# A change to a kernel

A Trainium2 kernel in raw Bass. Each change is traced through the code before it is run; then its result is given, and at the end why.

## The inputs

From the reference program:

~~~python
kernel_name = 'mk_prb_d2_jaxref_r4_7cb4f4'
~~~

The reference program's inputs, by name, type and shape:

~~~text
L0_attn_input_sequence: float32 [2, 2048, 256]
L0_attn_steps_raw: float32 [64]
L0_attn_G_raw: float32 [64]
L0_attn_A_raw: float32 [64]
L0_attn_B_mat: float32 [64, 256, 2]
L0_attn_C_mat: float32 [256, 64, 2]
L0_attn_D_vec: float32 [256]
L0_ffn_weights: float32 [256, 256]
L0_ffn_scale: float32 [256]
L0_ffn_bias: float32 [256]
L1_attn_W_qkv: float32 [256, 768]
L1_attn_b_qkv: float32 [768]
L1_attn_W_out: float32 [256, 256]
L1_attn_b_out: float32 [256]
L1_ffn_ln1_w: float32 [256]
L1_ffn_ln2_w: float32 [256]
L1_ffn_wqkv: float32 [384, 256]
L1_ffn_wo: float32 [256, 256]
L1_ffn_gate_w: float32 [8, 256]
L1_ffn_w13: float32 [8, 1024, 256]
L1_ffn_w2: float32 [8, 256, 512]
~~~

## The kernel

This version passes the check below. Parts that the changes do not touch are left out, as marked.

~~~python
from contextlib import ExitStack
import concourse.bass as bass
from concourse import mybir
ALU = mybir.AluOpType
ACT = mybir.ActivationFunctionType
AX = mybir.AxisListType
F32 = mybir.dt.float32
BF16 = mybir.dt.bfloat16
ds = bass.ds
P = 128
B, L, D = 2, 2048, 256
TOK = B * L
KD = D // P
TPB = 4
BT = TPB * P
NBLK = TOK // BT
# ... lines 17 to 23 left out
HEADS, HD = 16, 16
# ... lines 25 to 27 left out
KV = 4
VW = 32
AUG = 15
# ... lines 31 to 36 left out
NE, FFN = 8, 512
FT = FFN // P
SCALE = HD ** -0.5
class Chain:
    def __init__(self, eng, sem):
        self.eng, self.sem, self.start, self.n = eng, sem, 0, 0
    def did(self, ins):
        ins.then_inc(self.sem, 1)
        self.n += 1
    def settle(self):
        self.eng.wait_ge(self.sem, self.start + self.n)
    def enter(self, i, per):
        self.first, self.per = self.start + self.n, per
        self.start, self.n = i * per + self.first, 0
    def leave(self, times):
        assert self.n == self.per, (self.n, self.per)
        self.start, self.n = self.first + times * self.per, 0
def front(nc, A, M):
    with ExitStack() as ctx:
        def sb(name, shape, dt=F32):
            return ctx.enter_context(nc.sbuf_tensor(name, shape, dt))
        def sem(name):
            return nc.alloc_semaphore(name)
        x_in = [sb(f"f_x{s}", [P, TPB, D]) for s in range(2)]
# ... lines 61 to 65 left out
        rs = sb("f_rs", [P, TPB])
# ... lines 67 to 72 left out
        ident, xnT, f1, f2, pw = M["ident"], M["xnT"], M["f1"], M["f2"], M["pw"]
        s_const, s_const2 = sem("front_consts_loaded"), sem("front_params_loaded")
        s_x = [sem(f"front_x_loaded{s}") for s in range(2)]
# ... lines 76 to 79 left out
        s_dve, s_exp, s_arg, s_tanh, s_cf = (sem("front_dve"), sem("front_exp"), sem("front_tanh_arg"),
                                             sem("front_tanh"), sem("front_coefs"))
        AHEAD = 2 * KD
        x_d = A["x"].rearrange("b (n p) d -> p (b n) d", p=P)
        block = ctx.enter_context(nc.Block())
        @block.sync
        def _(sp):
            for c, name in enumerate(("steps", "G", "A")):
                for half in range(2):
                    sp.dma_start(par[64 * half:64 * half + 64, c:c + 1],
                                 A[name].rearrange("(p a) -> p a", a=1)).then_inc(s_const2, 16)
            with sp.Fori(0, NBLK // 2) as ip:
                for s in range(2):
                    sp.wait_ge(s_xfree, ip * 2 + (s + 1))
                    sp.dma_start(x_in[s][:, :, :], x_d[:, ds((ip * 2 + s) * TPB, TPB), :]).then_inc(s_x[s], 16)
        @block.gpsimd
        def _(pool):
            pool.dma_start(ident[:, :], A["c_ident"]).then_inc(s_const, 16)
            pool.dma_start(b_mat[:, :, :], A["b_mat"].rearrange("(k p) m -> p k m", p=P)).then_inc(s_const, 16)
        C = {n: cf[:, i:i + 1] for i, n in enumerate(
# ... lines 100 to 148 left out
            ch.did(v.tensor_scalar(C["A"], par[:, 2:3], 0.0, None, ALU.max))
# ... lines 150 to 155 left out
            ch.did(v.tensor_scalar(C["S"], C["sg"], 1.0, None, ALU.add))
# ... lines 157 to 223 left out
        def sb(name, shape, dt=F32):
            return ctx.enter_context(nc.sbuf_tensor(name, shape, dt))
# ... lines 226 to 228 left out
        s_dve = nc.alloc_semaphore("rec_dve")
        block = ctx.enter_context(nc.Block())
# ... lines 231 to 281 left out
def middle(nc, A, M):
    with ExitStack() as ctx:
        def sb(name, shape, dt=F32):
            return ctx.enter_context(nc.sbuf_tensor(name, shape, dt))
        def sem(name):
            return nc.alloc_semaphore(name)
        ps, ident, xnT, y = M["ps"], M["ident"], M["xnT"], M["f2"]
        x_in = [sb(f"m_x{s}", [P, TPB, D]) for s in range(2)]
# ... lines 290 to 296 left out
        hT = sb("m_hT", [P, KD, BT])
        sq = sb("m_sq", [P, TPB, D])
# ... lines 299 to 304 left out
        rs = sb("m_rs", [P, 2, TPB])
# ... lines 306 to 321 left out
        part = [sb(f"m_part{i}", [P, 3, BT], BF16) for i in range(2)]
        s_w = sem("mid_weights_loaded")
        s_wp = sem("mid_weights_prepared")
        s_x = [sem(f"mid_x_loaded{s}") for s in range(2)]
# ... lines 326 to 328 left out
        s_sq, s_h = sem("mid_squares_summed"), sem("mid_h_ready")
        s_xt, s_xT = sem("mid_xn_transposed"), sem("mid_xT_ready")
        s_ht, s_hT = sem("mid_h_transposed"), sem("mid_hT_ready")
# ... lines 332 to 335 left out
        s_st = [sem(f"mid_rows_stored{s}") for s in range(2)]
# ... lines 337 to 339 left out
        s_dve, s_act, s_zero = sem("mid_dve"), sem("mid_act"), sem("mid_zeroed")
# ... lines 341 to 348 left out
        block = ctx.enter_context(nc.Block())
        @block.gpsimd
        def _(pool):
            nc.gpsimd.memset(va[:, :, :, :], 0.0)
            nc.gpsimd.memset(vb[:, :, :, :], 0.0).then_inc(s_zero, 1)
            pool.wait_ge(s_zero, 1)
            nc.gpsimd.memset(va[:, :, :, HD:HD + 1], 1.0)
            nc.gpsimd.memset(vb[:, :, :, HD:HD + 1], 1.0).then_inc(s_zero, 1)
            with pool.Fori(0, NBLK // 2) as ip:
                for s in range(2):
                    blk = ip * 2 + s
                    pool.wait_ge(s_x1, blk + 1)
                    pool.dma_start(x_in[s][:, :, :], x_d[:, ds(blk * TPB, TPB), :]).then_inc(s_x[s], 16)
# ... lines 362 to 475 left out
        def _(act):
# ... lines 477 to 479 left out
            with act.Fori(0, NBLK // 2) as ip:
                for s in range(2):
                    blk = ip * 2 + s
                    for k in range(KD):
                        act.wait_ge(s_f, blk * KD + (k + 1))
                        sc.activation(f[:, k, :], ps[2 + k][:, :], ACT.Identity, bias=cols[:, k, 2:3],
                                      scale=cols[:, k, 1:2]).then_inc(s_fs, 1)
# ... lines 487 to 505 left out
                    for m in range(4):
                        act.wait_ge(s_pr, blk * 13 + (m + 1))
                        act.wait_ge(s_r, blk * NS + (m + 1))
                        sc.activation(xf[(s * NS + m) % 2][:, :], ps[BANK[m]][:, :], ACT.Identity,
                                      bias=(baq[:, m:m + 1] if m < 2 else ba[:, m:m + 1]),
                                      scale=(SCALE if m < 2 else 1.0)).then_inc(s_pa, 1)
                        act.wait_ge(s_pa, blk * 4 + (m + 5))
                        parts(m)
                        if m == 1:
                            for k in range(KD):
                                act.wait_ge(s_ht, blk * KD + (k + 1))
                                sc.activation(hT[:, k, :], ps[2 + k][:, :], ACT.Copy,
                                              scale=cols[:, k, 3:4]).then_inc(s_hT, 1)
# ... lines 519 to 522 left out
        def _(dve):
# ... lines 524 to 535 left out
            with dve.Fori(0, NBLK // 2) as ip:
                b = ip // 2
                ch.enter(ip, 2 * (2 * KD + 2 * TPB + 2 + 3))
                for s in range(2):
# ... lines 540 to 603 left out
                    for m in range(4, NS):
# ... lines 605 to 607 left out
                        sc = SCALE if m < 6 else 1.0
# ... lines 609 to 649 left out
        for at, what in [t for t in todo if t[0] == u]:
# ... lines 651 to 668 left out
    for i, (what, _) in enumerate(out):
# ... lines 670 to 673 left out
def attention(nc, A, M):
    with ExitStack() as ctx:
        def sb(name, shape, dt=F32):
            return ctx.enter_context(nc.sbuf_tensor(name, shape, dt))
        def sem(name):
            return nc.alloc_semaphore(name)
        ps, ident = M["ps"], M["ident"]
# ... lines 681 to 697 left out
        ps_o, ps_t = ps[6], ps[7]
        ps_tb = ps_t.bitcast(BF16)
        turned = ps_t.rearrange("p (j h c) -> p j h c", j=4, h=GH)
        s_c, s_z = sem("att_consts_loaded"), sem("att_zeroed")
# ... lines 702 to 706 left out
        s_sc = sem("att_scored")
        s_ex = sem("att_exp_done")
        s_pv = sem("att_value_product")
        s_oe = sem("att_out_copied")
        s_tt = sem("att_turned")
# ... lines 712 to 718 stand in the diff
        USES = NQB + 1
# ... lines 720 to 722 left out
        def run(eng, step):
# ... lines 724 to 740 left out
        LAST_TURNS = {n: uses_in(WORK)[("turn", n)] for n in range(NQB)}
        block = ctx.enter_context(nc.Block())
        @block.sync
        def _(sp):
            def load(r, i):
# ... lines 746 to 752 left out
                for n in range(NPROD):
                    at = AUG + n * HD
# ... lines 755 to 760 left out
                if second:
                    sp.dma_start(q_op[o][0:AUG, :, :], A["c_qb"]).then_inc(s_q[o], 16)
                    sp.dma_start(k_op[o][0:AUG, 0, :], A["c_kb"]).then_inc(s_q[o], 16)
                    sp.dma_start(v_op[o][:, :, 0:VW],
                                 vb_d[:, ds(b * KT, KT), ds(g * VW, VW)]).then_inc(s_v[o], 16)
                else:
                    sp.dma_start(q_op[o][0:AUG, :, :], A["c_qa"][:, ds(g * GH, GH), :]).then_inc(s_q[o], 16)
                    sp.dma_start(k_op[o][0:AUG, :, :], A["c_ka"][:, ds(g * GH, GH), :]).then_inc(s_q[o], 16)
                    sp.dma_start(v_op[o][:, :, :],
                                 va_d[:, ds(b * KT, KT), ds(g * GH * VW, GH * VW)]).then_inc(s_v[o], 16)
            def rows(r, i, use):
                sp.wait_ge(s_te, use + 2)
                for c in range(3):
                    sp.dma_start(q_op[r % 3][MROW + c:MROW + c + 1, :, :].rearrange("o h (k p) -> o (h k) p", p=P),
                                 mrow[:, c, :]
                                 ).then_inc(s_mr[r % 3], 16)
            for o in range(2):
                sp.sem_inc(s_os[o], 16)
            for dst, src in ((identb, "c_identb"), (mask_q, "c_maskq"), (mask_k, "c_maskk")):
                sp.dma_start(dst[:, :], A[src]).then_inc(s_c, 16)
# ... lines 781 to 783 left out
            def step(r, i):
                t = r + i * 3
                if r + 2 < STEPS:
                    sp.wait_ge(s_pv, before(t, NSC) + NPB)
                    load(r + 2, i)
                tb = t - NGB if r >= NGB else t
                b, g = tb // NG, tb % NG
                ao = M["ao_d"][r // NGB].rearrange("(k p) c -> p k c", p=P)
                for (what, n), use in uses_in(work_of(r)).items():
                    if what == "rows":
                        rows(r + 1, i, uses_before(t) + use)
                    else:
                        sp.wait_ge(s_te, uses_before(t) + (use + 2))
                        sp.dma_start(ao[:, ds(b * KT + n * 4, 4), ds(g * (GH * HD), GH * HD)],
                                     o_row[n % 2][:, :, :]).then_inc(s_os[n % 2], 16)
            run(sp, step)
            for o in range(2):
                sp.wait_ge(s_os[o], STEPS * NQB // 2 * 16 + 16)
# ... lines 802 to 807 stand in the diff
            pe.sem_inc(s_pv, NPB)
            pe.wait_ge(s_c, 48)
            pe.wait_ge(s_z, 1)
# ... lines 811 to 824 left out
            def turn_rows(n_step, use):
                pe.wait_ge(s_mp, n_step + 1)
                pe.wait_ge(s_te, use + 1)
                for c in range(3):
                    ins = pe.transpose(ps_tb[:, c * P:(c + 1) * P], mpart[:, c, :], identb[:, :])
                ins.then_inc(s_tt, 1)
# ... lines 831 to 836 left out
            def step(r, i):
# ... lines 838 to 844 left out
                for what, n in work:
# ... lines 846 to 849 left out
                    elif what == "score":
# ... lines 851 to 853 left out
                        pe.wait_ge(s_ex, before(t, NSC) + (n + 1))
# ... lines 855 to 859 left out
                        ins.then_inc(s_sc, 1)
                    elif what == "value":
# ... lines 862 to 865 left out
                        pe.wait_ge(s_ex, before(t, NSC) + (n + 1 + SCORES_AHEAD))
# ... lines 867 to 878 left out
        def _(act):
            act.sem_inc(s_ex, SCORES_AHEAD)
            act.sem_inc(s_oe, 1)
            def step(r, i):
                t = r + i * 3
                for what, n in work_of(r):
# ... lines 885 to 891 left out
                    elif what == "value" and (n + 1 == NSC or tiles[n + 1][0] != tiles[n][0]):
                        qb = tiles[n][0]
                        act.wait_ge(s_pv, before(t, NSC) + (n + 1 + NPB))
                        at = (uses_before(t) + LAST_TURNS[qb - 2] if qb >= 2
                              else uses_before(t) - USES + LAST_TURNS[qb + 2])
                        act.wait_ge(s_tt, at + (1 + TURNS_AHEAD))
                        nc.scalar.activation(o_sb[qb % 2][:, :], ps_o[:, :], ACT.Copy).then_inc(s_oe, 1)
            run(act, step)
        @block.vector
        def _(dve):
            v = nc.vector
            ch = Chain(dve, s_dve)
            dve.sem_inc(s_md, MAXES_AHEAD)
            dve.sem_inc(s_te, 1)
            dve.wait_ge(s_z, 1)
# ... lines 907 to 912 left out
            def rows(t, use, link, settle):
# ... lines 914 to 926 left out
                v.tensor_tensor(mpart[:, 2, 0:n], mrest[:, :], mpart[:, 1, 0:n], ALU.subtract).then_inc(s_mp, 1)
# ... lines 928 to 935 left out
            def step(r, i):
# ... lines 937 to 954 left out
            for r0 in (0, NGB):
# ... lines 956 to 961 left out
                step(r0 + 7, 0)
def after(nc, A, M):
    with ExitStack() as ctx:
        def sb(name, shape, dt=F32):
# ... lines 966 to 973 stand in the diff
        aoT = [sb(f"p_aoT{a}", [P, KD, BT]) for a in range(2)]
        w = [sb(f"p_w{a}", [P, KD, D]) for a in range(2)]
# ... lines 976 to 991 stand in the diff
        s_pj, s_xp = sem("post_projected"), sem("post_residual_ready")
        s_sq, s_ms, s_sd = sem("post_squares_summed"), sem("post_mean_square"), sem("post_rms_ready")
# ... lines 994 to 1000 stand in the diff
        block = ctx.enter_context(nc.Block())
        @block.sync
        def _(sp):
# ... lines 1004 to 1014 stand in the diff
                    sp.wait_ge(s_xp, blk + 1)
                    for tile, d in zip((ao[0][s], ao[1][s], x1[s], xn[s]), rows):
                        sp.dma_start(tile[:, :, :], d[:, ds(blk * TPB, TPB), :]).then_inc(s_in[s], 16)
# ... lines 1018 to 1026 stand in the diff
                    blk = ip * 2 + s
                    pe.wait_ge(s_in[s], ip * 64 + 64)
# ... lines 1029 to 1042 left out
                    pe.wait_ge(s_h, blk + 1)
                    for k in range(KD):
                        for j in range(TPB):
                            ins = pe.transpose(ps[k][:, j * P:(j + 1) * P], h2[:, j, k * P:(k + 1) * P], ident[:, :])
# ... lines 1047 to 1053 stand in the diff
                    for j in range(TPB):
                        ins = pe.transpose(ps[3][:, j * P:(j + 1) * P], lgT[:, j * P:(j + 1) * P], ident[:, :])
                    ins.then_inc(s_lx, 1)
                    pe.wait_ge(s_lg, blk + 1)
# ... lines 1058 to 1064 stand in the diff
                    for a in range(2):
                        for k in range(KD):
                            act.wait_ge(s_at, blk * 4 + (2 * a + k + 1))
                            sc.activation(aoT[a][:, k, :], ps[2 * a + k][:, :], ACT.Copy).then_inc(s_aoT, 1)
                    act.wait_ge(s_xp, blk + 3)
                    for j in range(TPB):
                        ins = sc.activation(sq[:, j, :], xp[:, j, :], ACT.Square, accum_out=ms[:, j:j + 1])
                    ins.then_inc(s_sq, 1)
                    act.wait_ge(s_ms, blk + 1)
# ... lines 1074 to 1091 stand in the diff
                    blk = ip * 2 + s
                    dve.wait_ge(s_in[s], ip * 64 + 64)
# ... lines 1094 to 1107 left out
                    v.tensor_tensor(res[:, ds(blk * TPB, TPB), :], r[:, :, :], xp[:, :, :], ALU.add).then_inc(s_xp, 1)
                    dve.wait_ge(s_sq, blk + 1)
                    v.tensor_scalar(msv[:, :], ms[:, :], 1.0 / D, LN_EPS, ALU.mult, ALU.add).then_inc(s_ms, 1)
# ... lines 1111 to 1131 stand in the diff
            step(v.tensor_tensor(pr[:, :, :], ex[:, :, :], wide(rsm), ALU.mult))
            ranks = rank[:, :].unsqueeze(1).to_broadcast([P, NT, NE])
            def first_of_largest(m, one, p):
                step(v.tensor_reduce(m[:, :], p[:, :, :], AX.X, ALU.max))
                step(v.tensor_tensor(eq[:, :, :], p[:, :, :], wide(m), ALU.is_equal))
# ... lines 1137 to 1247 stand in the diff
            return nc.dram_tensor(name, shape, dt).ap()
        M = {"x1_d": dram("x1_rows", (TOK, D)), "xn_d": dram("xn_rows", (TOK, D)),
# ... lines 1250 to 1255 stand in the diff
        M["ident"] = ctx.enter_context(nc.sbuf_tensor("ident", [P, P], F32))
        with ExitStack() as first:
            def sb(name, shape, dt=F32):
                return first.enter_context(nc.sbuf_tensor(name, shape, dt))
# ... lines 1260 to 1266 left out
        if stage == 1:
            s_o = nc.alloc_semaphore("dbg")
            with nc.Block() as block:
                @block.sync
                def _(sp):
                    sp.dma_start(out, M["x1_d"]).then_inc(s_o, 16)
                    sp.wait_ge(s_o, 16)
            return
        attention(nc, A, M)
        if stage == 2:
            s_o = nc.alloc_semaphore("dbg")
            with nc.Block() as block:
                @block.sync
                def _(sp):
                    sp.dma_start(out[0:2048], M["ao_d"][0][2048:]).then_inc(s_o, 16)
# ... lines 1282 to 1297 stand in the diff
    inv = (1.0 / 10000.0 ** (np.arange(0, HD, 2, dtype=np.float32) / np.float32(HD))).astype(np.float32)
    ang = (np.arange(L, dtype=np.float32)[:, None] * inv[None, :]).astype(np.float32)
    emb = np.concatenate([ang, ang], axis=1).T
    sign = np.where(np.arange(HD) < HD // 2, -1.0, 1.0).astype(np.float32)[:, None]
# ... lines 1302 to 1307 left out
    pos = np.arange(L)
# ... lines 1309 to 1322 left out
def kernel(**inputs):
# ... lines 1324 to 1345 left out
    feed, A = {}, {}
    for name, a in arrays.items():
        a = _np.ascontiguousarray(a)
        feed[f"in_{name}"] = a
        A[name] = nc.dram_tensor(f"in_{name}", a.shape, _mybir.dt.from_np(a.dtype), kind="ExternalInput").ap()
# ... lines 1351 to 1354 left out
~~~

## The check

Each version is built for the chip and then run in the instruction-level simulator with its race detector on. The run must end, and the outputs must be finite and agree with the reference within bounds. A version can fail by a data race, a semaphore race, a deadlock, NaN or inf, wrong values, a read of memory that it has not written, or a refusal by the build. The simulator fills memory that was never written with NaN and refuses most reads of bytes that still belong to an earlier tile.

## Change 1, to the kernel above

~~~diff
--- before.py
+++ after.py
@@ -712,7 +712,8 @@
         s_te = sem("att_turned_taken")
         s_mp = sem("att_max_parts_ready")
         s_os = [sem(f"att_rows_stored{i}") for i in range(2)]
-        s_dve = sem("att_dve")
+        s_dve, s_zs = sem("att_dve"), sem("att_zeros_stored")
+        zeros = sb("a_zeros", [P, 4, D])
         MAXES_AHEAD, SCORES_AHEAD, TURNS_AHEAD = 2, 2, NQB + 1
         tiles, maxes = score_tiles(), max_tiles()
         NSC, NMX = len(tiles), len(maxes)
@@ -802,6 +803,12 @@
         @block.gpsimd
         def _(pool):
             nc.gpsimd.memset(mpart[:, :, :], 0.0).then_inc(s_z, 1)
+            nc.gpsimd.memset(zeros[:, :, :], 0.0).then_inc(s_z, 1)
+            pool.wait_ge(s_z, 2)
+            hs = M["hs_d"].rearrange("(n p) d -> p n d", p=P)
+            for n in range(0, NTILES, 4):
+                pool.dma_start(hs[:, n:n + 4, :], zeros[:, :, :]).then_inc(s_zs, 16)
+            pool.wait_ge(s_zs, NTILES // 4 * 16)
         @block.tensor
         def _(pe):
             pe.sem_inc(s_tt, TURNS_AHEAD)
@@ -966,8 +973,7 @@
             return ctx.enter_context(nc.sbuf_tensor(name, shape, dt))
         def sem(name):
             return nc.alloc_semaphore(name)
-        ps, ident, res, h2T, wts = M["ps"], M["ident"], M["res"], M["h2T"], M["wts"]
-        NT = TOK // P
+        ps, ident, res, h2r, lg = M["ps"], M["ident"], M["res"], M["h2_rows"], M["logits"]
         ao = [[sb(f"p_ao{a}{s}", [P, TPB, D]) for s in range(2)] for a in range(2)]
         x1 = [sb(f"p_x1{s}", [P, TPB, D]) for s in range(2)]
         xn = [sb(f"p_xn{s}", [P, TPB, D]) for s in range(2)]
@@ -976,16 +982,13 @@
         bo = sb("p_bo", [P, D])
         xp = sb("p_xp", [P, TPB, D])
         r = sb("p_r", [P, TPB, D])
-        sq = sb("p_sq", [P, TPB, D])
+        sq = sb("p_sq", [P, TPB, D], BF16)
         h2 = sb("p_h2", [P, TPB, D])
+        h2T = sb("p_h2T", [P, KD, BT])
         ms, msv, sd, rs = (sb(f"p_{n}", [P, TPB]) for n in ("ms", "msv", "sd", "rs"))
-        ln2 = sb("p_ln2", [P, KD])
+        ln2 = sb("p_ln2", [P, D])
         gate = sb("p_gate", [P, KD, NE])
         lgT = sb("p_lgT", [P, BT])
-        lg = sb("p_lg", [P, NT, NE])
-        rank = sb("p_rank", [P, NE])
-        ex, pr, eq, one1, one2, p2 = (sb(f"p_{n}", [P, NT, NE]) for n in ("ex", "pr", "eq", "one1", "one2", "p2"))
-        m1, m2, rk, sm, rsm = (sb(f"p_{n}", [P, NT]) for n in ("m1", "m2", "rk", "sm", "rsm"))
         s_w, s_z = sem("post_weights_loaded"), sem("post_zeroed")
         s_in = [sem(f"post_rows_loaded{s}") for s in range(2)]
         s_at, s_aoT = sem("post_attention_turned"), sem("post_aoT_ready")
@@ -994,7 +997,7 @@
         s_h, s_ht, s_hT = sem("post_h_ready"), sem("post_h_turned"), sem("post_hT_ready")
         s_lt, s_lc, s_lx, s_lg = (sem("post_logits_transposed"), sem("post_logits_copied"),
                                   sem("post_logits_turned"), sem("post_logits_ready"))
-        s_arg, s_ex = sem("post_exp_argument"), sem("post_exp")
+        s_hk = sem("post_h_kept")
         s_dve = sem("post_dve")
         rows = [M["ao_d"][0], M["ao_d"][1], M["x1_d"], M["xn_d"]]
         rows = [d.rearrange("(n p) d -> p n d", p=P) for d in rows]
@@ -1004,11 +1007,10 @@
             for dst, src in ((w[0][:, :, :], A["w_out"].rearrange("(k p) m -> p k m", p=P)),
                              (w[1][:, :, :], A["wo"].rearrange("(k p) m -> p k m", p=P)),
                              (gate[:, :, :], A["gate"].rearrange("(k p) m -> p k m", p=P)),
-                             (ln2[:, :], A["ln2"].rearrange("(k p) -> p k", p=P)),
-                             (bo[:, :], A["b_out"].partition_broadcast(P)),
-                             (rank[:, :], A["c_rank"])):
-                with nc.allow_non_contiguous_dma(reason="a vector, one feature per partition"):
-                    sp.dma_start(dst, src).then_inc(s_w, 16)
+                             (ln2[:, :], A["ln2"].partition_broadcast(P)),
+                             (bo[:, :], A["b_out"].partition_broadcast(P))):
+                sp.dma_start(dst, src).then_inc(s_w, 16)
+            sp.dma_start(M["w13"][:, :, :], A["w13"].rearrange("e (k p) m -> p (e k) m", p=P)).then_inc(M["s_w13"], 16)
             with sp.Fori(0, NBLK // 2) as ip:
                 for s in range(2):
                     blk = ip * 2 + s
@@ -1018,9 +1020,13 @@
         @block.gpsimd
         def _(pool):
             nc.gpsimd.memset(lgT[:, :], 0.0).then_inc(s_z, 1)
+            pool.sem_inc(s_hk, 1)
+            with pool.Fori(0, NBLK) as blk:
+                pool.wait_ge(s_h, blk + 1)
+                nc.gpsimd.tensor_copy(h2r[:, ds(blk * TPB, TPB), :], h2[:, :, :]).then_inc(s_hk, 1)
         @block.tensor
         def _(pe):
-            pe.wait_ge(s_w, 96)
+            pe.wait_ge(s_w, 80)
             pe.wait_ge(s_z, 1)
             with pe.Fori(0, NBLK // 2) as ip:
                 for s in range(2):
@@ -1047,7 +1053,7 @@
                         ins.then_inc(s_ht, 1)
                     pe.wait_ge(s_hT, blk * KD + KD)
                     for k in range(KD):
-                        ins = pe.matmul(ps[2][0:NE, :], gate[:, k, :], h2T[:, k, ds(blk * BT, BT)],
+                        ins = pe.matmul(ps[2][0:NE, :], gate[:, k, :], h2T[:, k, :],
                                         start=(k == 0), stop=(k == KD - 1))
                     ins.then_inc(s_lt, 1)
                     pe.wait_ge(s_lc, blk + 1)
@@ -1058,7 +1064,7 @@
         @block.scalar
         def _(act):
             sc = nc.scalar
-            act.wait_ge(s_w, 96)
+            act.wait_ge(s_w, 80)
             with act.Fori(0, NBLK // 2) as ip:
                 for s in range(2):
                     blk = ip * 2 + s
@@ -1074,18 +1080,15 @@
                     sc.activation(sd[:, :], msv[:, :], ACT.Sqrt).then_inc(s_sd, 1)
                     for k in range(KD):
                         act.wait_ge(s_ht, blk * KD + (k + 1))
-                        sc.activation(h2T[:, k, ds(blk * BT, BT)], ps[k][:, :], ACT.Copy,
-                                      scale=ln2[:, k:k + 1]).then_inc(s_hT, 1)
+                        sc.activation(h2T[:, k, :], ps[k][:, :], ACT.Copy).then_inc(s_hT, 1)
                     act.wait_ge(s_lt, blk + 1)
                     sc.activation(lgT[0:NE, :], ps[2][0:NE, :], ACT.Copy).then_inc(s_lc, 1)
-            act.wait_ge(s_arg, 1)
-            sc.activation(ex[:, :, :], ex[:, :, :], ACT.Exp).then_inc(s_ex, 1)
         @block.vector
         def _(dve):
             v = nc.vector
             ch = Chain(dve, s_dve)
             dve.sem_inc(s_xp, 2)
-            dve.wait_ge(s_w, 96)
+            dve.wait_ge(s_w, 80)
             with dve.Fori(0, NBLK // 2) as ip:
                 ch.enter(ip, 2 * 6)
                 for s in range(2):
@@ -1111,21 +1114,88 @@
                     dve.wait_ge(s_sd, blk + 1)
                     ch.did(v.reciprocal(rs[:, :], sd[:, :]))
                     ch.settle()
+                    dve.wait_ge(s_hk, blk + 1)
                     for j in range(TPB):
-                        ins = v.tensor_scalar(h2[:, j, :], xp[:, j, :], rs[:, j:j + 1], None, ALU.mult)
+                        ins = v.scalar_tensor_tensor(h2[:, j, :], xp[:, j, :], rs[:, j:j + 1], ln2[:, :],
+                                                     ALU.mult, ALU.mult)
                     ins.then_inc(s_h, 1)
                     dve.wait_ge(s_lx, blk + 1)
                     v.tensor_copy(lg[:, ds(blk * TPB, TPB), :],
                                   ps[3].rearrange("p (j e) -> p j e", j=TPB)[:, :, 0:NE]).then_inc(s_lg, 1)
             ch.leave(NBLK // 2)
-            dve.wait_ge(s_lg, NBLK)
+TR = P
+NTILES = TOK * 2 // TR + NE
+PER = TOK // TR
+def route(nc, A, M):
+    with ExitStack() as ctx:
+        def sb(name, shape, dt=F32):
+            return ctx.enter_context(nc.sbuf_tensor(name, shape, dt))
+        def sem(name):
+            return nc.alloc_semaphore(name)
+        ps, lg, h2r, pos, wt = M["ps"], M["logits"], M["h2_rows"], M["pos"], M["wt"]
+        NT = TOK // P
+        rank = sb("r_rank", [P, NE])
+        steps = sb("r_steps", [P, NE, PER])
+        tiles = sb("r_tiles", [P, NTILES])
+        upper = sb("r_upper", [P, P])
+        ones = sb("r_ones", [P, NE * NT])
+        ex, pr, eq, p2 = (sb(f"r_{n}", [P, NT, NE]) for n in ("ex", "pr", "eq", "p2"))
+        one = [sb(f"r_one{n}", [P, NT, NE]) for n in range(2)]
+        m = [sb(f"r_m{n}", [P, NT]) for n in range(2)]
+        rk, sm, rsm = (sb(f"r_{n}", [P, NT]) for n in ("rk", "sm", "rsm"))
+        sel = sb("r_sel", [P, NE, NT])
+        cum = sb("r_cum", [P, NE, NT])
+        tot, base, full, need, end, count = (sb(f"r_{n}", [P, NE]) for n in
+                                             ("tot", "base", "full", "need", "end", "count"))
+        more = sb("r_more", [P, NE, PER])
+        at = sb("r_at", [P, NTILES, NE])
+        et = sb("r_et", [P, NTILES])
+        posf = [sb(f"r_posf{n}", [P, NT]) for n in range(2)]
+        s_w = sem("route_consts_loaded")
+        s_arg, s_ex = sem("route_exp_argument"), sem("route_exp")
+        s_tot, s_cnt = sem("route_totals_ready"), sem("route_counts_ready")
+        s_pos, s_sc = sem("route_places_ready"), sem("route_rows_scattered")
+        s_one, s_dve = sem("route_ones"), sem("route_dve")
+        block = ctx.enter_context(nc.Block())
+        @block.sync
+        def _(sp):
+            for dst, src in ((rank[:, :], "c_rank"), (steps[:, :, :], "c_steps"), (tiles[:, :], "c_tiles"),
+                             (upper[:, :], "c_upper")):
+                sp.dma_start(dst, A[src]).then_inc(s_w, 16)
+            sp.dma_start(M["w2"][:, :, :], A["w2"].rearrange("e (k p) m -> p (e k) m", p=P)).then_inc(M["s_w2"], 16)
+        @block.scalar
+        def _(act):
+            act.wait_ge(s_arg, 1)
+            nc.scalar.activation(ex[:, :, :], ex[:, :, :], ACT.Exp).then_inc(s_ex, 1)
+        @block.tensor
+        def _(pe):
+            pe.wait_ge(s_w, 64)
+            pe.wait_ge(s_one, 1)
+            pe.wait_ge(s_tot, 1)
+            pe.matmul(ps[0][:, 0:NE], upper[:, :], tot[:, :], start=True, stop=True).then_inc(s_cnt, 1)
+            pe.matmul(ps[1][:, 0:NE], ones[:, 0:P], tot[:, :], start=True, stop=True).then_inc(s_cnt, 1)
+        @block.gpsimd
+        def _(pool):
+            nc.gpsimd.memset(ones[:, :], 1.0).then_inc(s_one, 1)
+            pool.wait_ge(s_pos, 1)
+            for n in range(NT):
+                for c in range(2):
+                    pool.indirect_dma_start(
+                        out=M["hs_d"], out_offset=bass.IndirectOffsetOnAxis(ap=pos[c][:, n:n + 1], axis=0),
+                        in_=h2r[:, n, :], in_offset=None).then_inc(s_sc, 16)
+            pool.wait_ge(s_sc, NT * 2 * 16)
+        @block.vector
+        def _(dve):
+            v = nc.vector
+            ch = Chain(dve, s_dve)
             def wide(t):
                 return t[:, :].unsqueeze(2).to_broadcast([P, NT, NE])
             def step(ins):
                 ch.did(ins)
                 ch.settle()
-            step(v.tensor_reduce(m1[:, :], lg[:, :, :], AX.X, ALU.max))
-            v.tensor_tensor(ex[:, :, :], lg[:, :, :], wide(m1), ALU.subtract).then_inc(s_arg, 1)
+            dve.wait_ge(s_w, 64)
+            step(v.tensor_reduce(m[0][:, :], lg[:, :, :], AX.X, ALU.max))
+            v.tensor_tensor(ex[:, :, :], lg[:, :, :], wide(m[0]), ALU.subtract).then_inc(s_arg, 1)
             dve.wait_ge(s_ex, 1)
             step(v.tensor_reduce(sm[:, :], ex[:, :, :], AX.X, ALU.add))
             step(v.reciprocal(rsm[:, :], sm[:, :]))
@@ -1137,111 +1207,244 @@
                 step(v.tensor_tensor(eq[:, :, :], eq[:, :, :], ranks, ALU.mult))
                 step(v.tensor_reduce(rk[:, :], eq[:, :, :], AX.X, ALU.max))
                 step(v.tensor_tensor(one[:, :, :], eq[:, :, :], wide(rk), ALU.is_equal))
-            first_of_largest(m1, one1, pr)
-            step(v.scalar_tensor_tensor(p2[:, :, :], one1[:, :, :], -2.0, pr[:, :, :], ALU.mult, ALU.add))
-            first_of_largest(m2, one2, p2)
-            step(v.tensor_tensor(sm[:, :], m1[:, :], m2[:, :], ALU.add))
+            first_of_largest(m[0], one[0], pr)
+            step(v.scalar_tensor_tensor(p2[:, :, :], one[0][:, :, :], -2.0, pr[:, :, :], ALU.mult, ALU.add))
+            first_of_largest(m[1], one[1], p2)
+            step(v.tensor_tensor(sm[:, :], m[0][:, :], m[1][:, :], ALU.add))
             step(v.reciprocal(rsm[:, :], sm[:, :]))
-            step(v.tensor_tensor(eq[:, :, :], one1[:, :, :], one2[:, :, :], ALU.add))
-            step(v.tensor_tensor(eq[:, :, :], eq[:, :, :], pr[:, :, :], ALU.mult))
-            step(v.tensor_tensor(wts[:, :, :], eq[:, :, :], wide(rsm), ALU.mult))
+            for c in range(2):
+                step(v.tensor_tensor(wt[c][:, :], m[c][:, :], rsm[:, :], ALU.mult))
+            dve.wait_ge(s_one, 1)
+            step(v.tensor_tensor(sel[:, :, :].rearrange("p e n -> p n e"), one[0][:, :, :], one[1][:, :, :], ALU.add))
+            step(v.tensor_tensor_scan(cum[:, :, :].rearrange("p e n -> p (e n)"), ones[:, :],
+                                      sel[:, :, :].rearrange("p e n -> p (e n)"), 0.0, ALU.mult, ALU.add))
+            step(v.tensor_copy(tot[:, 0:1], cum[:, 0:1, NT - 1]))
+            v.tensor_tensor(tot[:, 1:], cum[:, 1:, NT - 1], cum[:, 0:NE - 1, NT - 1], ALU.subtract).then_inc(s_tot, 1)
+            dve.wait_ge(s_cnt, 2)
+            step(v.tensor_copy(count[:, :], ps[1][:, 0:NE]))
+            step(v.tensor_tensor(more[:, :, :], count[:, :].unsqueeze(2).to_broadcast([P, NE, PER]), steps[:, :, :],
+                                 ALU.is_gt))
+            step(v.tensor_reduce(need[:, :], more[:, :, :], AX.X, ALU.add))
+            step(v.tensor_tensor_scan(end[:, :], ones[:, 0:NE], need[:, :], 0.0, ALU.mult, ALU.add))
+            step(v.tensor_tensor(full[:, :], end[:, :], need[:, :], ALU.subtract))
+            step(v.scalar_tensor_tensor(base[:, :], full[:, :], float(TR), ps[0][:, 0:NE], ALU.mult, ALU.add))
+            step(v.tensor_scalar(base[:, :], base[:, :], -1.0, None, ALU.add))
+            step(v.tensor_tensor(base[:, 1:], base[:, 1:], cum[:, 0:NE - 1, NT - 1], ALU.subtract))
+            step(v.tensor_tensor(cum[:, :, :], cum[:, :, :], base[:, :].unsqueeze(2).to_broadcast([P, NE, NT]),
+                                 ALU.add))
+            for c in range(2):
+                step(v.tensor_tensor(eq[:, :, :], one[c][:, :, :], cum[:, :, :].rearrange("p e n -> p n e"), ALU.mult))
+                step(v.tensor_reduce(posf[c][:, :], eq[:, :, :], AX.X, ALU.add))
+                step(v.tensor_copy(pos[c][:, :], posf[c][:, :]))
+            dve.sem_inc(s_pos, 1)
+            step(v.tensor_tensor(at[:, :, :], tiles[:, :].unsqueeze(2).to_broadcast([P, NTILES, NE]),
+                                 end[:, :].unsqueeze(1).to_broadcast([P, NTILES, NE]), ALU.is_ge))
+            step(v.tensor_reduce(et[:, :], at[:, :, :], AX.X, ALU.add))
+            step(v.tensor_scalar(et[:, :], et[:, :], float(NE - 1), None, ALU.min))
+            step(v.tensor_copy(M["tile_expert"][:, :], et[:, :]))
 def experts(nc, A, M, out):
     with ExitStack() as ctx:
         def sb(name, shape, dt=F32):
             return ctx.enter_context(nc.sbuf_tensor(name, shape, dt))
         def sem(name):
             return nc.alloc_semaphore(name)
-        ps, res, h2T, wts = M["ps"], M["res"], M["h2T"], M["wts"]
-        w13 = [sb(f"e_w13{s}", [P, KD, 2 * FFN]) for s in range(2)]
-        w2 = [sb(f"e_w2{s}", [P, FT, D]) for s in range(2)]
-        act_out = [sb(f"e_silu{i}", [P, BT]) for i in range(2)]
-        g = [sb(f"e_g{s}", [P, FT, BT]) for s in range(2)]
-        s_w = [sem(f"exp_weights_loaded{s}") for s in range(2)]
-        s_up, s_si = sem("exp_up_ready"), sem("exp_silu_ready")
-        s_gp = sem("exp_product_ready")
-        s_dn = sem("exp_down_ready")
-        s_acc = sem("exp_added")
-        s_out = sem("exp_stored")
-        DOWN_AHEAD = (NBLK + 2) * TPB
-        out_v = out.rearrange("(n p) d -> p n d", p=P)
+        ps, ident, w13, w2 = M["ps"], M["ident"], M["w13"], M["w2"]
+        x_in = [sb(f"e_x{s}", [P, D]) for s in range(2)]
+        hT = [sb(f"e_hT{s}", [P, KD, P]) for s in range(2)]
+        si = [sb(f"e_silu{s}", [P, FFN]) for s in range(2)]
+        g = [sb(f"e_g{s}", [P, FFN]) for s in range(2)]
+        gT = [sb(f"e_gT{s}", [P, FT, P]) for s in range(2)]
+        y = [sb(f"e_y{s}", [P, D]) for s in range(2)]
+        ps_g, ps_u, ps_t = ps[0:2], ps[2:4], ps[4:6]
+        ps_h, ps_y = ps[6], ps[7]
+        s_x = [sem(f"exp_rows_loaded{s}") for s in range(2)]
+        s_ht, s_hT = sem("exp_rows_turned"), sem("exp_hT_ready")
+        s_up, s_si, s_g = sem("exp_up_ready"), sem("exp_silu_ready"), sem("exp_product_ready")
+        s_gt, s_gT = sem("exp_product_turned"), sem("exp_gT_ready")
+        s_dn, s_y = sem("exp_down_ready"), sem("exp_result_copied")
+        s_st = [sem(f"exp_results_stored{s}") for s in range(2)]
+        AHEAD = 2
+        hs_d = M["hs_d"].rearrange("(n p) d -> p n d", p=P)
+        ys_d = M["ys_d"].rearrange("(n p) d -> p n d", p=P)
         block = ctx.enter_context(nc.Block())
         @block.sync
         def _(sp):
-            with sp.Fori(0, NE // 2) as ep:
-                for es in range(2):
-                    sp.wait_ge(s_dn, (ep * 2 + es) * (NBLK * TPB) + (DOWN_AHEAD - NBLK * TPB))
-                    e = ds(ep * 2 + es, 1)
-                    sp.dma_start(w13[es][:, :, :], A["w13"][e, :, :].rearrange("o (k p) m -> p (o k) m", p=P)
-                                 ).then_inc(s_w[es], 16)
-                    sp.dma_start(w2[es][:, :, :], A["w2"][e, :, :].rearrange("o (k p) m -> p (o k) m", p=P)
-                                 ).then_inc(s_w[es], 16)
-            for blk in range(NBLK):
-                sp.wait_ge(s_acc, ((NE - 1) * NBLK + blk + 1) * TPB + TPB)
-                sp.dma_start(out_v[:, blk * TPB:(blk + 1) * TPB, :],
-                             res[:, blk * TPB:(blk + 1) * TPB, :]).then_inc(s_out, 16)
-            sp.wait_ge(s_out, NBLK * 16)
+            for s in range(2):
+                sp.sem_inc(s_st[s], 16)
+            def load(n, s):
+                sp.wait_ge(s_ht, n + 1)
+                sp.dma_start(x_in[s][:, :], hs_d[:, ds(n, 1), :].rearrange("p o d -> p (o d)")).then_inc(s_x[s], 16)
+            def store(n, s):
+                sp.wait_ge(s_y, n + (1 + AHEAD))
+                sp.dma_start(ys_d[:, ds(n, 1), :].rearrange("p o d -> p (o d)"), y[s][:, :]).then_inc(s_st[s], 16)
+            for n in range(4):
+                load(n, n % 2)
+            with sp.Fori(0, NTILES // 2 - 2) as i:
+                for s in range(2):
+                    load(i * 2 + (s + 4), s)
+                    store(i * 2 + s, s)
+            for n in range(NTILES - 4, NTILES):
+                store(n, n % 2)
+            for s in range(2):
+                sp.wait_ge(s_st[s], NTILES // 2 * 16 + 16)
         @block.tensor
         def _(pe):
-            pe.sem_inc(s_dn, DOWN_AHEAD)
-            with pe.Fori(0, NE // 2) as ep:
-                for es in range(2):
-                    with pe.Fori(0, NBLK // 2) as ip:
-                        pe.wait_ge(s_w[es], ep * 32 + 32)
-                        for s in range(2):
-                            n = ep * (2 * NBLK) + ip * 2 + (es * NBLK + s)
-                            for f in range(FT):
-                                pe.wait_ge(s_gp, n * FT + (f + 1))
-                                for part in range(2):
-                                    at = part * FFN + f * P
-                                    for k in range(KD):
-                                        ins = pe.matmul(ps[2 * (f % 2) + part], w13[es][:, k, at:at + P],
-                                                        h2T[:, k, ds((ip * 2 + s) * BT, BT)],
-                                                        start=(k == 0), stop=(k == KD - 1))
-                                ins.then_inc(s_up, 1)
-                        for s in range(2):
-                            n = ep * (2 * NBLK) + ip * 2 + (es * NBLK + s)
-                            pe.wait_ge(s_gp, n * FT + (FT + 2))
-                            for j in range(TPB):
-                                pe.wait_ge(s_acc, n * TPB + (j + 1))
-                                for f in range(FT):
-                                    ins = pe.matmul(ps[4 + j][:, 0:D], g[s][:, f, j * P:(j + 1) * P],
-                                                    w2[es][:, f, :], start=(f == 0), stop=(f == FT - 1))
-                                ins.then_inc(s_dn, 1)
+            pe.sem_inc(s_ht, AHEAD)
+            pe.sem_inc(s_gt, AHEAD)
+            pe.sem_inc(s_dn, AHEAD)
+            pe.wait_ge(M["s_w13"], 16)
+            pe.wait_ge(M["s_w2"], 16)
+            def expert(n):
+                return pe.value_load(M["tile_expert"][0:1, ds(n, 1)], min_val=0, max_val=NE - 1)
+            def turn_rows(i, n, s):
+                pe.wait_ge(s_x[s], i * 16 + 16)
+                pe.wait_ge(s_hT, n + (AHEAD - 1))
+                for k in range(KD):
+                    ins = pe.transpose(ps_h[:, s * D + k * P:s * D + (k + 1) * P], x_in[s][:, k * P:(k + 1) * P],
+                                       ident[:, :])
+                ins.then_inc(s_ht, 1)
+            def up(n, s):
+                e = expert(n)
+                pe.wait_ge(s_hT, n + (1 + AHEAD))
+                pe.wait_ge(s_g, n + 1)
+                for part, bank in enumerate((ps_g[s], ps_u[s])):
+                    for k in range(KD):
+                        ins = pe.matmul(bank[:, :], hT[s][:, k, :],
+                                        w13[:, ds(e * KD + k, 1), part * FFN:(part + 1) * FFN].rearrange(
+                                            "p o m -> p (o m)"), start=(k == 0), stop=(k == KD - 1))
+                ins.then_inc(s_up, 1)
+            def turn_products(n, s):
+                pe.wait_ge(s_g, n + (1 + AHEAD))
+                pe.wait_ge(s_gT, n + 1)
+                for f in range(FT):
+                    ins = pe.transpose(ps_t[s][:, f * P:(f + 1) * P], g[s][:, f * P:(f + 1) * P], ident[:, :])
+                ins.then_inc(s_gt, 1)
+            def down(n, s):
+                e = expert(n)
+                pe.wait_ge(s_gT, n + (1 + AHEAD))
+                pe.wait_ge(s_y, n + (AHEAD - 1))
+                for f in range(FT):
+                    ins = pe.matmul(ps_y[:, s * D:(s + 1) * D], gT[s][:, f, :],
+                                    w2[:, ds(e * FT + f, 1), :].rearrange("p o m -> p (o m)"),
+                                    start=(f == 0), stop=(f == FT - 1))
+                ins.then_inc(s_dn, 1)
+            turn_rows(0, 0, 0)
+            up(0, 0)
+            turn_rows(0, 1, 1)
+            up(1, 1)
+            turn_rows(1, 2, 0)
+            turn_products(0, 0)
+            with pe.Fori(0, NTILES // 2 - 2) as i:
+                for s in range(2):
+                    n = i * 2 + (s + 2)
+                    up(n, s)
+                    turn_rows(i + (1 + s), n + 1, 1 - s)
+                    turn_products(n - 1, 1 - s)
+                    down(n - 2, s)
+            n = NTILES - 2
+            up(n, 0)
+            turn_rows(NTILES // 2 - 1, n + 1, 1)
+            turn_products(n - 1, 1)
+            down(n - 2, 0)
+            up(n + 1, 1)
+            turn_products(n, 0)
+            down(n - 1, 1)
+            turn_products(n + 1, 1)
+            down(n, 0)
+            down(n + 1, 1)
         @block.scalar
         def _(act):
-            with act.Fori(0, NE // 2) as ep:
-                for es in range(2):
-                    with act.Fori(0, NBLK // 2) as ip:
-                        for s in range(2):
-                            n = ep * (2 * NBLK) + ip * 2 + (es * NBLK + s)
-                            for f in range(FT):
-                                act.wait_ge(s_up, n * FT + (f + 1))
-                                act.wait_ge(s_gp, n * FT + (f + 1))
-                                nc.scalar.activation(act_out[f % 2][:, :], ps[2 * (f % 2)], ACT.Silu
-                                                     ).then_inc(s_si, 1)
+            act.sem_inc(s_hT, AHEAD)
+            act.sem_inc(s_gT, AHEAD)
+            def rows(n, s):
+                act.wait_ge(s_ht, n + (1 + AHEAD))
+                act.wait_ge(s_up, n + 1)
+                nc.scalar.activation(hT[s][:, :, :].rearrange("p k t -> p (k t)"), ps_h[:, s * D:(s + 1) * D],
+                                     ACT.Copy).then_inc(s_hT, 1)
+            def silu(n, s):
+                act.wait_ge(s_up, n + (1 + AHEAD))
+                act.wait_ge(s_g, n + 1)
+                nc.scalar.activation(si[s][:, :], ps_g[s][:, :], ACT.Silu).then_inc(s_si, 1)
+            def products(n, s):
+                act.wait_ge(s_gt, n + (1 + AHEAD))
+                act.wait_ge(s_dn, n + 1)
+                nc.scalar.activation(gT[s][:, :, :].rearrange("p f t -> p (f t)"), ps_t[s][:, :],
+                                     ACT.Copy).then_inc(s_gT, 1)
+            rows(0, 0)
+            rows(1, 1)
+            silu(0, 0)
+            with act.Fori(0, NTILES // 2 - 1) as i:
+                for s in range(2):
+                    n = i * 2 + (s + 2)
+                    rows(n, s)
+                    silu(n - 1, 1 - s)
+                    products(n - 2, s)
+            n = NTILES
+            silu(n - 1, 1)
+            products(n - 2, 0)
+            products(n - 1, 1)
         @block.vector
         def _(dve):
             v = nc.vector
-            dve.sem_inc(s_gp, 2)
-            dve.sem_inc(s_acc, TPB)
-            with dve.Fori(0, NE // 2) as ep:
-                for es in range(2):
-                    with dve.Fori(0, NBLK // 2) as ip:
-                        for s in range(2):
-                            n = ep * (2 * NBLK) + ip * 2 + (es * NBLK + s)
-                            dve.wait_ge(s_dn, n * TPB + (DOWN_AHEAD - TPB))
-                            for f in range(FT):
-                                dve.wait_ge(s_si, n * FT + (f + 1))
-                                v.tensor_tensor(g[s][:, f, :], act_out[f % 2][:, :], ps[2 * (f % 2) + 1],
-                                                ALU.mult).then_inc(s_gp, 1)
-                        for s in range(2):
-                            n = ep * (2 * NBLK) + ip * 2 + (es * NBLK + s)
-                            for j in range(TPB):
-                                dve.wait_ge(s_dn, n * TPB + (j + 1 + DOWN_AHEAD))
-                                tile = ds((ip * 2 + s) * TPB + j, 1)
-                                v.scalar_tensor_tensor(res[:, tile, :], ps[4 + j][:, 0:D].unsqueeze(1),
-                                                       wts[:, tile, ds(ep * 2 + es, 1)].rearrange("p a b -> p (a b)"),
-                                                       res[:, tile, :], ALU.mult, ALU.add).then_inc(s_acc, 1)
+            dve.sem_inc(s_up, AHEAD)
+            dve.sem_inc(s_g, AHEAD)
+            dve.sem_inc(s_y, AHEAD)
+            def product(n, s):
+                dve.wait_ge(s_si, n + 1)
+                dve.wait_ge(s_gt, n + 1)
+                v.tensor_tensor(g[s][:, :], si[s][:, :], ps_u[s][:, :], ALU.mult).then_inc(s_g, 1)
+            def result(i, n, s):
+                dve.wait_ge(s_dn, n + (1 + AHEAD))
+                dve.wait_ge(s_st[s], i * 16 + 16)
+                v.tensor_copy(y[s][:, :], ps_y[:, s * D:(s + 1) * D]).then_inc(s_y, 1)
+            product(0, 0)
+            product(1, 1)
+            with dve.Fori(0, NTILES // 2 - 1) as i:
+                for s in range(2):
+                    n = i * 2 + (s + 2)
+                    product(n, s)
+                    result(i, n - 2, s)
+            for s in range(2):
+                result(NTILES // 2 - 1, NTILES - 2 + s, s)
+def combine(nc, A, M, out):
+    with ExitStack() as ctx:
+        def sem(name):
+            return nc.alloc_semaphore(name)
+        NT, R = TOK // P, 4
+        res, pos, wt = M["res"], M["pos"], M["wt"]
+        y = [[ctx.enter_context(nc.sbuf_tensor(f"c_y{c}{i}", [P, D], F32)) for i in range(R)] for c in range(2)]
+        s_g = [[sem(f"comb_gathered{c}{i}") for i in range(R)] for c in range(2)]
+        s_a, s_b, s_out = sem("comb_first_added"), sem("comb_second_added"), sem("comb_stored")
+        out_v = out.rearrange("(n p) d -> p n d", p=P)
+        block = ctx.enter_context(nc.Block())
+        @block.gpsimd
+        def _(pool):
+            for n in range(NT):
+                if n >= R:
+                    pool.wait_ge(s_b, n - R + 1)
+                for c in range(2):
+                    pool.indirect_dma_start(
+                        out=y[c][n % R][:, :], out_offset=None, in_=M["ys_d"],
+                        in_offset=bass.IndirectOffsetOnAxis(ap=pos[c][:, n:n + 1], axis=0)
+                    ).then_inc(s_g[c][n % R], 16)
+        @block.vector
+        def _(dve):
+            v = nc.vector
+            for n in range(NT):
+                dve.wait_ge(s_g[0][n % R], (n // R + 1) * 16)
+                v.scalar_tensor_tensor(res[:, n, :], y[0][n % R][:, :], wt[0][:, n:n + 1], res[:, n, :],
+                                       ALU.mult, ALU.add).then_inc(s_a, 1)
+                dve.wait_ge(s_g[1][n % R], (n // R + 1) * 16)
+                dve.wait_ge(s_a, n + 1)
+                v.scalar_tensor_tensor(res[:, n, :], y[1][n % R][:, :], wt[1][:, n:n + 1], res[:, n, :],
+                                       ALU.mult, ALU.add).then_inc(s_b, 1)
+        @block.sync
+        def _(sp):
+            for b in range(NBLK):
+                sp.wait_ge(s_b, (b + 1) * TPB)
+                sp.dma_start(out_v[:, b * TPB:(b + 1) * TPB, :],
+                             res[:, b * TPB:(b + 1) * TPB, :]).then_inc(s_out, 16)
+            sp.wait_ge(s_out, NBLK * 16)
 def program(nc, A, out, stage):
     with ExitStack() as ctx:
         def dram(name, shape, dt=F32):
@@ -1250,6 +1453,7 @@
              "qa_d": dram("qa_parts", (3, B * D, L), BF16), "ka_d": dram("ka_parts", (3, B * D, L), BF16),
              "qb_d": dram("qb_parts", (3, B * D, L), BF16), "kb_d": dram("kb_parts", (3, B * KV * HD, L), BF16),
              "va_d": dram("va_tiles", (TOK, HEADS * VW)), "vb_d": dram("vb_tiles", (TOK, KV * VW)),
+             "hs_d": dram("expert_rows", (NTILES * TR, D)), "ys_d": dram("expert_results", (NTILES * TR, D)),
              "ao_d": [dram(f"attention{i}_rows", (TOK, D)) for i in range(2)]}
         M["banks"] = ctx.enter_context(nc.psum_tensor("banks", [P, 8, 512], F32))
         M["ps"] = [M["banks"][:, i, :] for i in range(8)]
@@ -1282,16 +1486,31 @@
                     sp.dma_start(out[2048:], M["ao_d"][1][2048:]).then_inc(s_o, 16)
                     sp.wait_ge(s_o, 32)
             return
-        M["res"] = ctx.enter_context(nc.sbuf_tensor("res", [P, TOK // P, D], F32))
-        M["h2T"] = ctx.enter_context(nc.sbuf_tensor("h2T", [P, KD, TOK], F32))
-        M["wts"] = ctx.enter_context(nc.sbuf_tensor("wts", [P, TOK // P, NE], F32))
-        after(nc, A, M)
-        experts(nc, A, M, out)
+        def keep(name, shape, dt=F32):
+            return ctx.enter_context(nc.sbuf_tensor(name, shape, dt))
+        NT = TOK // P
+        M["res"] = keep("res", [P, NT, D])
+        M["logits"] = keep("logits", [P, NT, NE])
+        M["pos"] = [keep(f"place{c}", [P, NT], mybir.dt.uint32) for c in range(2)]
+        M["wt"] = [keep(f"weight{c}", [P, NT]) for c in range(2)]
+        M["tile_expert"] = keep("tile_expert", [P, NTILES], mybir.dt.int32)
+        M["w13"] = keep("w13", [P, NE * KD, 2 * FFN])
+        M["s_w13"], M["s_w2"] = nc.alloc_semaphore("w13_loaded"), nc.alloc_semaphore("w2_loaded")
+        with ExitStack() as rows:
+            M["h2_rows"] = rows.enter_context(nc.sbuf_tensor("h2_rows", [P, NT, D], F32))
+            after(nc, A, M)
+            M["w2"] = rows.enter_context(nc.sbuf_tensor("w2", [P, NE * FT, D], F32))
+            route(nc, A, M)
+            experts(nc, A, M, out)
+        combine(nc, A, M, out)
 def constants():
     import numpy as np
     bf = np.dtype("bfloat16")
     c = {"c_ident": np.eye(P, dtype=np.float32), "c_identb": np.eye(P, dtype=np.float32).astype(bf)}
     c["c_rank"] = np.tile(np.arange(NE, 0, -1, dtype=np.float32), (P, 1))
+    c["c_steps"] = np.tile(np.arange(PER, dtype=np.float32) * TR, (P, NE, 1))
+    c["c_tiles"] = np.tile(np.arange(NTILES, dtype=np.float32), (P, 1))
+    c["c_upper"] = np.triu(np.ones((P, P), np.float32), 1)
     q, k = np.arange(P)[:, None], np.arange(P)[None, :]
     c["c_maskq"] = np.where(k > q, MASKED, 0.0).astype(np.float32).astype(bf)
     c["c_maskk"] = np.ascontiguousarray(c["c_maskq"].T)
~~~

### Trace

1. The hunks, in order.
 - attention: `zeros` [P,4,D] (4096 B), `s_zs`, a second `memset` that increments `s_z`, and DMAs that clear `hs_d`.
 - after: `h2T` becomes one block, `ln2` a broadcast row, `sq` BF16; the routing buffers leave. `s_w` goes from 96 to 80, a `w13` load is added, and Pool copies `h2` to `h2_rows` under `s_hk`. The DVE uses `scalar_tensor_tensor`.
 - route: new. Top-2 selection, counts (banks 0, 1), `pos`, `wt`, `tile_expert`, scatter to `hs_d`, load of `w2`.
 - experts: rewritten over 72 row tiles. Banks 0-1 gate, 2-3 up, 4-5 turned products, 6 turned rows in two halves, 7 results in two halves.
 - combine: new. Gathers from `ys_d`, then adds into `res`.
 - program and constants: persistent tensors, DRAM tensors, three constants.

2. Attention clearing. NTILES = 8192/128 + 8 = 72, so `range(0, NTILES, 4)` gives 18 DMAs and the last wait is 288 = 18*16. `pool.wait_ge(s_z, 2)` orders both memsets before the DMAs. Can the PE's and DVE's `wait_ge(s_z, 1)` be met by the wrong memset? Each Q7 core takes instructions in order, and completion needs all eight cores, so the `mpart` memset completes no later than the second. The first increment belongs to `mpart`. Attention's full space total is in left-out lines.

3. Space in `after`. Kept: `res` 32768, logits 1024, pos and wt 512, tile_expert 288, `w13` 16*1024*4 = 65536, `h2_rows` 32768, ident 512: 133408 B. Local: ao 16384, x1 8192, xn 8192, aoT 8192, w 4096, bo 1024, xp 4096, r 4096, sq 2048, h2 4096, h2T 4096, ln2 1024, lgT 2048, small 128: 67712 B. The sum 201120 is below the usable space, about 208 KiB by the Trainium skill's SBUF page. With `w2` (32768), route adds about 16 KB and experts 18 KB to 166176; both fit.

4. `after` semaphores. Five DMAs now increment `s_w`, which is 80. Pool pre-increments `s_hk` to 1, and the DVE waits `s_hk >= blk + 1` before rewriting `h2`. At blk 0 the pre-increment meets it; at blk 1 copy 0 must be done; at blk 7 copies 0 to 6. Pool waits `s_h >= blk + 1`, reached by the last of four in-order DVE writes. For the single `h2T`, ACT has already passed `act.wait_ge(s_lt, blk + 1)` for the previous block, so those matmuls have finished reading. The `sq` accumulator `ms` stays F32.

5. Weight loads. `e (k p) m -> p (e k) m` merges: e steps KD rows of k. The PE waits for `s_w13` and `s_w2` at 16 before any matmul in experts. The `w2` storage is allocated after `after` closes.

6. Route arithmetic. `cum` is an inclusive scan over 256 (e, n) values; `tot` takes differences at NT-1. `upper` is triu with offset 1, so the product is the sum over lower partitions. `base` = first tile*128 + prefix - 1 - earlier experts' scan, which gives unique rows. `more` compares count with 0, 128, ..., 3968, hence ceil(count/128). Tiles total at most 72. `dve.sem_inc(s_pos, 1)` follows a settled chain, so both `pos` tensors are complete. The 64 scatters end at 1024, matching the wait. Destination rows are distinct, and padding rows keep the zeros. `tile_expert` is clamped to 7, so `e * KD + k` is at most 15 and `e * FT + f` at most 31.

7. Experts trip counts. Loads cover 0-3 then 4-71; stores 0-67 then 68-71. PE loop trips cover n = 2 to 69, with 70 and 71 in the tail. The last `turn_rows(35, 71, 1)` needs `s_x[1]` = 576 = 36*16. `s_st` ends at 592, as waited. Can it lock? In body n, `turn_products(n - 1)` needs `silu(n - 1)`, which follows `rows(n)`; the transpose of rows n was already issued. `down(n - 2)` needs ACT's `products(n - 2)`, whose transposes came one body earlier. No cycle appears.

8. Pre-increments. `s_up` gets 2 from the DVE and later ones from the PE. The PE's first `up(0)` waits `s_g >= 1`, incremented by the DVE after `s_up`, so the sources are ordered.

9. Bank 6 halves. Can ACT read one half in `rows(n - 1)` while the PE writes the other in `turn_rows(n)`? The wait `s_hT >= n + (AHEAD - 1)` is n + 1; with 2 pre-incremented it proves only rows 0 to n-2. But `up(n - 1)` stands before `turn_rows(n)` and waits `s_hT >= n + 2`, which proves rows(n-1). Both prologue and loop keep this order, so bank 6 is safe.

10. Bank 7 halves. `down(n)` waits `s_y >= n + (AHEAD - 1)` = n + 1. With 2 from the DVE, n - 1 results are proved: 0 to n-2. Take n = 5: `s_y >= 6` proves results 0 to 3. `result(4)` reads `ps_y[:, 0:256]`; `down(5)` writes `ps_y[:, 256:512]`, the same bank 7 and all four quadrants. Does another wait cover result(4)?
 - PE order before `down(5)`: `down(4)`, `up(7)`, `turn_rows(8)`, `turn_products(6)`.
 - `turn_products(6)` waits `s_g >= 9`, proving product 6. The DVE runs `product(6)` and then `result(4)`, so result(4) comes after the proved point.
 - `up(7)` waits `s_g >= 8`, only product 5.
 - `turn_rows(8)` needs load 8, issued after `store(3)`, which proves result 3.
 - `s_gT >= 8` proves ACT's products 5, which waits on PE work only.
 Nothing orders `result(4)` before `down(5)`. `result(4)` itself waits `s_dn >= 7`, which is `down(4)`, and not `down(5)`. The rescue found for bank 6 has no counterpart here.

11. Severity. The Trainium skill's PSUM page states that TensorE writing and VectorE reading one bank and quadrant at once is a collision even at disjoint columns, and that guards must be by bank. In time, four transposes stand between product 6 and `down(5)`, so actual overlap may be rare, but no semaphore forbids it. Whether the detector judges by ordering or by bytes cannot be read from the code.

12. Combine. `y[c][n % R]` is reused after `s_b >= n - R + 1`, so slot 0 at n = 4 waits for result 0; `s_a` orders the two adds. Each slot has its own gather semaphore. `s_b` reaches 32 for the last store.

13. Weighing. The arithmetic, counts and space hold. The one fault is the shared bank 7: the wait lets the PE write one half while the DVE reads the other. The forecast is a reported PSUM bank conflict in experts. The remaining chance of passing rests on a detector that ignores disjoint halves or an overlap that never happens.

Verdict before the run: it fails with a data race (chance of passing: 31 in 100).

### Result

The version failed with a data race.

~~~text
PsumBankConflict: PSUM bank conflict (core 0): PE WRITE(banks) and the earlier DVE READ(banks) both use PSUM bank 7, partitions 0-31, and nothing orders them: the earlier instruction is DVE instruction #2831 and engine PE is only synchronized with DVE instructions through #2830.
Prior Instruction I-28879 : DVE TensorCopy wait:S[exp_results_stored0]>=R[DVE_tmp_28876] out=[dt.float32@e_y0_set:[[256, 128], [1, 256]]] in=[dt.float32@banks_set+3584:[[4096, 128], [1, 256]]]  update:S[exp_result_copied]++1
Current Instruction I-28463 :  PE Matmult out=[dt.float32@banks_set+3840:[[4096, 128], [1, 256]]] in=[dt.float32@w2_set:R[PE_tmp_28461][[8192, 128], [1, 256]], dt.float32@e_gT1_set:[[512, 128], [1, 128]]] start_tensor_calc=True stop_tensor_calc=False tile_size=(128, 128) tile_position=(0, 0) 
~~~

## Trying a fix

Step 10 found this fault. DVE #2831 is a `result` reading bank 7 at offset 3584; the PE matmul of the following odd-numbered `down` writes offset 3840, while PE is ordered only through #2830. `down(n)` must prove `result(n - 1)`, hence `s_y` at n + 2.

~~~diff
--- before.py
+++ after.py
@@ -1323,5 +1323,5 @@
                 e = expert(n)
                 pe.wait_ge(s_gT, n + (1 + AHEAD))
-                pe.wait_ge(s_y, n + (AHEAD - 1))
+                pe.wait_ge(s_y, n + AHEAD)
                 for f in range(FT):
                     ins = pe.matmul(ps_y[:, s * D:(s + 1) * D], gT[s][:, f, :],
~~~

With 2 pre-incremented, `n + AHEAD` proves results 0 to n-1, so no read of bank 7 remains when `down(n)` writes it. The new risk is a lock. `result(n - 1)` needs `down(n - 1)`, `product(n + 1)` and `store(n - 3)`, all fed by PE work issued before `down(n)`; in the tail, `down(71)` needs result 70, fed by `down(70)` and `store(68)`. Bank 6 is already guarded. A fault hidden in the rest of `experts` or in `combine` is the remaining doubt. Chance of passing: 89 in 100.

The patched version passed the check.

The run confirms that the raised `s_y` wait orders the bank 7 accesses, and that no later fault in `experts` or `combine` fails this check; the patched version was not run on a chip. The patch cures the fault. It gives up letting `down(n)` start while `result(n - 1)` still reads. Running `result` before `product` in the DVE loop would be another place, but `down(71)` would still need its own guard.

## Why change 1 failed

The rule is the PSUM page's in the Trainium skill: guard by bank and quadrant, not by address. Before the change, the down matmuls wrote a separate bank for each j, `ps[4 + j]`, and the wait `s_acc >= n * TPB + (j + 1)` proved the DVE's last read of that bank.

A chip would be exposed as well: the page measures TensorE writes against VectorE reads at disjoint columns as collisions with error 1004 and mostly wrong data. Whether these two overlap in time on a chip is not run.

The trace in hindsight. Step 10 decided it, and its count and its search for another covering wait hold.

The failing run settles the doubt left open in steps 11 and 13: the detector judges by missing order and by bank, and disjoint halves do not excuse the pair. It stopped at its first report, so it could not test the rest. The patched version ran to the end with bank 6 untouched, which agrees with step 9, and without a lock, which agrees with step 7. Step 2 left attention's space total to left-out lines; the build took both versions.

To carry over. When two double-buffered halves share one PSUM bank and quadrant, recount the writer's wait after subtracting the pre-increments. Unless the other half's read is ordered after the write, the writer must prove that this read has finished too, through that wait or an earlier one on the same engine.
